# Two decoder layers: self-attention, masked cross-attention and mixture-of-experts feed-forward

A Trainium2 kernel in raw Bass, and a series of changes to it. Each change is traced through the code, then its result is given.

The kernel runs 16 batches through two layers, one batch and layer (an item) per round, and each round overlaps three items: cross-attention of item t, the experts of item t − 1, and the keys, values and self-attention of item t + 1. A planner, `Plan` with `weave`, builds one global list of steps from several queues, using a timing model, target places and the dependencies kept in `x.of`. Each engine then emits its own steps in list order: the PE does the matmuls, VectorE and ScalarE drain PSUM banks in two rings, GpSimd does row work, and the sync queue issues DMAs. Ordering across engines comes from semaphore waits, many of them on a step's own ring number or on the steps in `x.of`, such as `d_made`, `d_read`, `a_made` and `kc_moved`. Buffers such as `ctxT`, `k_hi`, `kc` and the two `mid` tiles are rewritten for later items.

## The inputs

The reference program's inputs, by name, type and shape:

~~~text
x: float32 [16, 256, 128]
ctx_1024: float32 [16, 1601, 128]
mask_BxSxS_ik0: int32 [16, 256, 256]
mask_BxSxS2_if1: int32 [16, 256, 1601]
L0_xattn_sa_wq: float32 [128, 128]
L0_xattn_sa_bq: float32 [128]
L0_xattn_sa_wk: float32 [128, 128]
L0_xattn_sa_bk: float32 [128]
L0_xattn_sa_wv: float32 [128, 128]
L0_xattn_sa_bv: float32 [128]
L0_xattn_sa_wo: float32 [128, 128]
L0_xattn_sa_bo: float32 [128]
L0_xattn_ca_wq: float32 [128, 128]
L0_xattn_ca_bq: float32 [128]
L0_xattn_ca_wk: float32 [128, 128]
L0_xattn_ca_bk: float32 [128]
L0_xattn_ca_wv: float32 [128, 128]
L0_xattn_ca_bv: float32 [128]
L0_xattn_ca_wo: float32 [128, 128]
L0_xattn_ca_bo: float32 [128]
L0_xattn_ln1_g: float32 [128]
L0_xattn_ln1_b: float32 [128]
L0_xattn_ln2_g: float32 [128]
L0_xattn_ln2_b: float32 [128]
L0_xattn_ln3_g: float32 [128]
L0_xattn_ln3_b: float32 [128]
L0_xattn_router_w: float32 [128, 8]
L0_xattn_router_b: float32 [8]
L0_xattn_e_w1: float32 [8, 128, 512]
L0_xattn_e_b1: float32 [8, 512]
L0_xattn_e_w2: float32 [8, 512, 128]
L0_xattn_e_b2: float32 [8, 128]
L1_xattn_norm1_w: float32 [128]
L1_xattn_norm2_w: float32 [128]
L1_xattn_norm3_w: float32 [128]
L1_xattn_sa_wq: float32 [128, 128]
L1_xattn_sa_wk: float32 [128, 128]
L1_xattn_sa_wv: float32 [128, 128]
L1_xattn_sa_wo: float32 [128, 128]
L1_xattn_ca_wq: float32 [128, 128]
L1_xattn_ca_wk: float32 [128, 128]
L1_xattn_ca_wv: float32 [128, 128]
L1_xattn_ca_wo: float32 [128, 128]
L1_xattn_gate_w: float32 [8, 128]
L1_xattn_exp_w1: float32 [8, 512, 128]
L1_xattn_exp_w2: float32 [8, 128, 512]
L1_xattn_sh_w1: float32 [512, 128]
L1_xattn_sh_w2: float32 [128, 512]
~~~

## The kernel

This version passes the check below. Parts that the changes do not touch are left out, as marked.

~~~python
from contextlib import ExitStack
from dataclasses import dataclass, field
import numpy as np
import concourse.bass as bass
from concourse import mybir
F32 = mybir.dt.float32
F32R = mybir.dt.float32r
BF16 = mybir.dt.bfloat16
I32 = mybir.dt.int32
U32 = mybir.dt.uint32
ALU = mybir.AluOpType
ACT = mybir.ActivationFunctionType
AX = mybir.AxisListType.X
B, S, D, SK = 16, 256, 128, 1601
H, HD = 16, 8
P = 128
QT = S // P
HG = 4
NG = H // HG
GR = HG * HD
QROWS = 3 * GR
HP = 32
ROWS = 3 * HD
MROW = ROWS
VW = HD + 1
VCOLS = H * VW
VPAD = HP - VW
E0, E1, FF, TOPK = 8, 8, 512, 2
NF = FF // P
EPS = 1e-5
BIG = 2.0 ** 100
SCALE = float(1.0 / np.sqrt(np.float32(HD)))
KT = 13
KP = 7
BANK = 512
KEYS = 401
TAIL = 68
CHUNKS = SK // BANK
EXPERT_SLOTS = 2
LAST = 2 * B
def spans(n, step):
    return [(a, min(step, n - a)) for a in range(0, n, step)]
def wide(ap, n):
    return ap.unsqueeze(1).to_broadcast([ap.shape[0], n, ap.shape[1]])
# ... lines 45 to 66 left out
COST = {"SC": 0.2, "WV": 0.47, "MC": 0.1, "MS": 0.35, "SS": 0.35, "WS": 0.9, "QP": 0.9, "KC": 0.7, "VC": 0.75,
        "EF": 0.87, "ES": 0.9, "OT": 0.5, "OPT": 0.3, "OPM": 0.45, "XT": 0.3, "EBT": 0.3, "EBM": 0.45, "RT": 0.2,
        "NC": 0.3, "NS": 0.3, "SV": 0.55}
LATER = {"XT": 1.5, "RM1": 1.5, "LN1": 1.5, "RM2": 3.5, "LN2": 4.0, "OT": 2.0, "OPT": 1.5, "OPM": 1.0, "RT": 3.0,
         "R2": 3.0, "R3": 3.0, "EBT": 1.5, "EBM": 1.0, "NS": 1.5, "ML": 8.0}
D_RING = ("QP", "SV", "MS", "NS", "MC", "NC", "OT", "OPM", "KC", "VC", "RT", "EBM", "ES")
A_RING = ("XT", "SS", "WS", "SC", "OPT", "EBT", "EF")
def cost_of(item):
    if isinstance(item, list):
        return sum(cost_of(x) for x in item)
    return item.k0 if item.kind == "PAUSE" else COST.get(item.kind, 0.05)
def spaced(steps):
    return [(x, cost_of(x) + (0 if isinstance(x, list) else LATER.get(x.kind, 0))) for x in steps]
DVE_US = {"QP": 0.62, "KC": 0.98, "VC": 0.52, "SV": 0.37, "MS": 0.6, "NS": 0.33, "NC": 0.33, "MC": (0.6, 0.65), "OT": 0.5,
          "OPM": 0.34, "RT": (0.6, 1.4), "EBM": 0.34, "ES": 0.31, "NR": 0.2, "LN1": 1.0, "RM1": 0.7, "MK": 0.8, "R2": 1.8,
          "R3": 1.6}
ACT_US = {"SC": 0.495, "SS": 0.495, "WS": 0.29, "XT": 0.29, "OPT": 0.29, "EF": (0.72, 0.5), "EBT": 0.27, "WV": 0.29}
POOL_US = {"LN2": 3.1, "RM2": 1.5, "RS": 0.75}
FILL = {"QP": 0.87, "KC": 0.68, "VC": 0.74, "SV": 0.5, "MS": 0.32, "NS": 0.22, "NC": 0.22, "MC": 0.1, "OT": 0.45,
        "OPM": 0.43, "RT": 0.1, "EBM": 0.43, "ES": 0.9, "SC": (0.09, 0.3), "SS": 0.32, "WS": 0.87, "XT": 0.22, "OPT": 0.22,
        "EF": 0.87, "EBT": 0.2, "WV": 0.43, "LX": 3.0, "CL": 8.0, "KD": 10.0, "ML": 8.0, "EL": 4.0, "ST": 3.0}
SHAPES = {"SC": ("RR", "FR"), "MC": "RR", "MS": "FR", "SS": "FR", "WV": "CC", "WS": "CC"}
PE_OUT, IN_PE, PASS, TURN, TABLE, SPLIT = 0.2, 0.13, 0.1, 0.1, 1.3, 2.1
WAVE, MASK, TWO_WAVES = 0.004, 0.215, 0.33
BANKS = 7
BY_READER = {"OPM": ("x_in", "mid", "stored"), "EBM": ("xe",), "ES": ("xe", "comb"), "MC": ("mask",)}
LENGTH = (145, 160)
class Model:
    def __init__(self, other=None):
        self.pe, self.dve, self.act, self.pool = (other.pe, other.dve, other.act, other.pool) if other else (0, 0, 0, 0)
        self.banks = list(other.banks) if other else [0] * BANKS
        self.table, self.shape = (other.table, other.shape) if other else (ACT.Exp, "F")
        self.splits = list(other.splits) if other else [0] * 4
        self.ready, self.older, self.held = {}, other, []
    def when(self, step):
        model = self
        while model:
            if id(step) in model.ready:
                return model.ready[id(step)]
            model = model.older
        return 0
    def cost(self, table, x):
        us = table.get(x.kind, 0.05)
        return us[x.l] if isinstance(us, tuple) else us
    def place(self, x):
        taken = {n for y in x.beat[:x.beat.index(x)] for n in y.banks} if x.led else ()
        return [min((n for n in range(BANKS) if n not in taken), key=lambda n: max(self.pe, self.banks[n]))]
    def read(self, x, kind, second):
        made, idle = self.pe + PE_OUT, 0
        if kind in D_RING:
            second = max(second, self.splits[0]) if kind == "QP" else second
            idle = max(0, second - max(self.dve, made))
            self.dve = max(self.dve, made, second) + (0.3 if kind == "MC" and x.c == CHUNKS else self.cost(DVE_US, x))
            done = self.dve + PASS
            for n in x.banks:
                self.banks[n] = done + IN_PE
            if kind == "QP":
                self.pool = done = max(self.pool, done) + SPLIT
                self.splits = self.splits[1:] + [done]
        elif kind in A_RING:
            table = ACT.Gelu if kind == "EF" and x.l == 0 else ACT.Exp
            drain = self.cost(ACT_US, x)
            drain = drain - 0.21 if kind == "SC" and x.last else drain
            if kind in ("EF", "SC", "SS") and table != self.table:
                drain, self.table = drain + TABLE, table
            self.act = max(self.act, made) + drain
            done = self.act + PASS
            if kind == "EF" and x.l == 1:
                self.dve = max(self.dve, done) + 0.6
                done = self.dve + PASS
            self.banks[x.banks[0]] = done + IN_PE
        else:
            done = self.pe
            if x.last:
                self.act = max(self.act, made) + self.cost(ACT_US, x)
                done = self.act + PASS
        self.ready[id(x)] = done + IN_PE
        return idle
    def add(self, x):
        by_reader = BY_READER.get(x.kind, ())
        first = max([self.when(y) for n, y in x.of.items() if y is not None and n not in by_reader], default=0)
        second = max([self.when(y) for n, y in x.of.items() if y is not None and n in by_reader], default=0)
        if x.kind in D_RING or x.kind in A_RING or x.kind == "WV":
            x.banks = [] if x.kind == "WV" else self.place(x)
            begin = max([self.pe, first] + [self.banks[n] for n in x.banks])
            shapes = SHAPES.get(x.kind, "FF")
            shapes = shapes[x.l] if isinstance(shapes, tuple) else shapes
            begin += TURN if not x.led and shapes[0] != self.shape else 0
            idle = begin - self.pe
            first_wave = shapes[1] == "R" and self.shape == "R"
            self.shape = shapes[1]
            if x.kind == "MC":
                n = [y for y in x.beat if y.kind == "MC"].index(x)
                self.pe = begin + (WAVE if n % HG else 0.22 + (0.1 if first_wave else 0))
            elif x.kind in ("SC", "MS", "SS"):
                self.pe = begin + (MASK if shapes[0] == "F" else 0)
                n = x.beat.index(x)
                self.held = (self.held if n else []) + [x]
                for n in x.banks:
                    self.banks[n] = 1e9
                if x is not [y for y in x.beat if y.kind != "MC"][-1]:
                    return idle
                more = TURN if shapes[0] == "F" else 0.1 if first_wave and not x.led else 0
                idle += more
                self.pe += more + TWO_WAVES
                held, self.held = self.held, []
                for y in held:
                    idle += self.read(y, y.kind, second)
                return idle
            else:
                self.pe = begin + self.cost(FILL, x)
            return idle + self.read(x, x.kind, second)
        if x.kind in POOL_US:
            self.pool = max(self.pool, self.pe, first) + self.cost(POOL_US, x)
            self.ready[id(x)] = self.pool + IN_PE
            return 0
        if x.kind in DVE_US:
            idle = max(0, first - max(self.dve, self.pe))
            self.dve = max(self.dve, first) + self.cost(DVE_US, x)
            self.ready[id(x)] = self.dve + IN_PE + (0.9 if x.kind in ("LN1", "RM1") else 0)
            return idle
        self.ready[id(x)] = max(self.pe, first) + self.cost(FILL, x)
        return 0
NEAR, AHEAD, SOON, MOST, SLACK = 0.05, 30.0, 0.3, 4, 6
def weave(plan, length, *lists):
    model = plan.model
    queues = []
    for begin, end, steps in lists:
        timed = spaced(steps)
        total, done, queue = sum(cost for _, cost in timed), 0.0, []
        for x, cost in timed:
            place = length * (begin + (end - begin) * (done + cost_of(x) / 2) / total)
            if isinstance(x, list) or x.kind != "PAUSE":
                queue.append((place, x if isinstance(x, list) else [x]))
            done += cost
        queues.append(queue[::-1])
    pending = {id(x) for queue in queues for _, piece in queue for x in piece}
    pending |= {id(x) for group in plan.groups for x in group} | {id(x) for x in plan.follow}
    out = []
    def put(steps):
        for x in list(steps):
            model.add(x)
            pending.discard(id(x))
            out.append(x)
            if x.kind != "MC" and x.beat and x is x.beat[-1]:
                free = [n for n in range(BANKS) if model.banks[n] <= model.pe + SOON and
                        not any(n in y.banks for y in x.beat)]
                more = plan.pull(model, pending, min(MOST, len(free)))
                x.beat.extend(more)
                for y in more:
                    y.beat, y.led = x.beat, True
                    model.add(y)
                    pending.discard(id(y))
                    out.append(y)
    def follow():
        while plan.follow and (plan.follow[0].kind == "NR" or model.when(plan.follow[0].of["nr"]) <= model.pe + SOON):
            put([plan.follow.pop(0)])
    while any(queues):
        follow()
        soonest = min(queue[-1][0] for queue in queues if queue)
        best = None
        for which, queue in enumerate(queues):
            if not queue or queue[-1][0] > soonest + AHEAD:
                continue
            place, piece = queue[-1]
            own = {id(x) for x in piece}
            if any(id(y) in pending - own for x in piece for y in x.of.values()):
                continue
            trial = Model(model)
            idle = sum(trial.add(x) for x in piece)
            if best is None or idle + NEAR * place < best[0]:
                best = idle + NEAR * place, which
        if best is None:
            steps = [plan.follow.pop(0)] if plan.follow else beat_of(plan.pull(model, pending, MOST, True))
            put(steps)
            continue
        _, piece = queues[best[1]].pop()
        put(piece)
        if piece[0].kind == "SC" and plan.behind(piece[0]):
            follow()
            steps = plan.pull(model, pending, MOST)
            if steps:
                put(beat_of(steps))
    return out
def beat_of(steps):
    for n, x in enumerate(steps):
        x.beat, x.led = steps, n > 0
    return steps
def key_tiles(x):
    return [2 * x.i, 2 * x.i + 1] if not x.last else [2 * x.i]
class Plan:
    def __init__(self):
        self.at = {}
        self.waiting, self.groups, self.follow, self.pulled = [], [], [], 0
        self.model = Model()
    def make(self, kind, needs="", **more):
        step = Step(kind, **more)
        step.of = {name: self.at[name] for name in needs.split() if name in self.at}
        return step
    def put(self, name, *args, **more):
        step = self.make(*args, **more)
        self.at[name] = step
        return step
    def pause(self, us):
        return [Step("PAUSE", k0=us)]
    def loads(self, l, p, batch):
        return [self.put("x_in", "LX", "x_in_read", l=l, batch=batch), self.put("ctx", "CL", "ctx_read", batch=batch)]
    def self_masks(self, p, batch):
        out = []
        for i in range(2):
            out += self.mask(p, i, batch)
            self.at["mself"] = out[-1]
            if "ss" in self.at:
                out[-1].of["ss"] = self.at["ss"]
        return out
    def cross_masks(self, p, batch):
        out = []
        for i in range(2, 7):
            out += self.mask(p, i, batch)
            self.at["mcross", p] = out[-1]
        return out
    def mask(self, p, i, batch):
        load = self.put("words", "ML", p=p, i=i, batch=batch)
        if "mask" in self.at:
            load.of["mask"] = self.at["mask"]
        return [load, self.put("mask", "MK", "words", p=p, i=i)]
    def self_attention(self, l, p):
        out = []
        if l:
            out += [self.put("rms", "RM1", "x_in", l=l, role="s", i=8, p=p),
                    self.put("normed", "RM2", "rms", l=l, role="s", i=8, p=p)]
        xt = self.put("xs", "XT", "normed" if l else "x_in", l=l, role="s", p=p)
        out.append(xt)
        if not l:
            out.append(self.put("x_in", "RS", "xs x_in", l=l, role="s", p=p))
        for c in range(2):
            out.append(self.put(("qs", c), "QP", "xs", l=l, i=0, c=c, p=p))
            out.append(self.put(("ks", c), "QP", "xs", l=l, i=1, c=c, p=p))
        out.append(self.put("vs", "SV", "xs", l=l, p=p))
        out += self.pause(5.0)
        for g in range(NG + 1):
            for pair in (2, 0):
                steps = []
                for j in (pair, pair + 1) if g < NG else ():
                    steps.append(self.put("ms", "MS", l=l, p=p, g=g, j=j))
                    steps[-1].of.update(qs=self.at["qs", g // 2], ks=self.at["ks", g // 2])
                    if l:
                        steps[-1].of["mself"] = self.at["mself"]
                if g:
                    for j in (2 - pair, 3 - pair):
                        steps.append(self.put("ss", "SS", l=l, p=p, g=g - 1, j=j))
                        steps[-1].of["ns"] = self.at["ns", g - 1]
                out.append(beat_of(steps))
            out += self.pause(1.5)
            if g < NG:
                out.append(self.put(("ns", g), "NS", "ms", l=l, p=p, g=g))
            if g:
                out.append(self.put("ws", "WS", "ss vs", l=l, p=p, g=g - 1))
        out += self.pause(1.5)
        for i in range(QT):
            out.append(self.put("ots", "OT", "ws", l=l, role="s", i=i, p=p))
        out.append(self.put("opts", "OPT", "ots", l=l, role="s", p=p))
        out.append(self.put(("mid", p), "OPM", "opts x_in", l=l, role="s", p=p))
        self.at["x_in_read"] = self.at["mid", p]
        mid = self.at["mid", p]
        if l:
            first = self.put("rms", "RM1", l=l, role="s", i=9, p=p)
            first.of["x"] = mid
            out += [first, self.put("normed", "RM2", "rms", l=l, role="s", i=9, p=p)]
        else:
            first = self.put("lns", "LN1", l=l, role="s", i=2, p=p)
            first.of["x"] = mid
            out += [first, self.put("normed", "LN2", "lns", l=l, role="s", i=2, p=p)]
        out.append(self.put("xc", "XT", "normed", l=l, role="c", p=p))
        if not l:
            out.append(self.put(("mid", p), "RS", "xc normed", l=l, role="c", p=p))
        for c in range(2):
            out.append(self.put(("qc", p, c), "QP", "xc", l=l, i=2, c=c, p=p))
        return out
    def keys(self, l, p):
        out = []
        for c, (k0, kn) in enumerate(spans(SK, KEYS)):
            step = self.put("kl", "KC", "ctx", l=l, c=c, k0=k0, kn=kn, p=p)
            if c == 0:
                step.of.update({("moved", g): self.at.get(("moved", g)) for g in range(NG)})
            out.append(step)
        return out
    def values(self, l, p):
        out = []
        for i in range(0, KT, 3):
            out.append(self.put(("vc", p), "VC", "ctx", l=l, i=i, last=i == 12, p=p))
        self.at["ctx_read"] = out[-1]
        return out
    def move_keys(self, g):
        return [self.put(("moved", g), "KD", "kl sc", g=g)]
    def maxima(self, t):
        l, p = t // B, t % 2
        for g in range(NG):
            out = [self.put("mc", "MC", l=l, p=p, g=g, i=qt, j=j, c=c, k0=c * BANK, kn=BANK)
                   for qt in range(QT) for c in range(CHUNKS) for j in (2, 3, 0, 1)]
            out += [self.put("mc", "MC", l=l, p=p, g=g, j=j, c=CHUNKS, k0=SK - TAIL, kn=TAIL) for j in (2, 3, 0, 1)]
            out[0].of.update(q=self.at["qc", p, g // 2], moved=self.at["moved", g])
            if l:
                out[0].of["mask"] = self.at["mcross", p]
            out.append(self.put("nr", "NR", "mc", l=l, p=p, g=g))
            out.append(self.put(("nc", p, g), "NC", "nr", l=l, p=p, g=g))
            self.groups.append(out)
    def pull(self, model, pending, most, late=False):
        out = []
        while len(out) < most and self.groups:
            x = self.groups[0][0]
            needs = [y for name, y in x.of.items() if name != "mask"]
            if any(id(y) in pending for y in x.of.values()):
                break
            if not late and any(model.when(y) > model.pe + SOON for y in needs):
                break
            out.append(self.groups[0].pop(0))
            self.pulled += 1
            if self.groups[0][0].kind == "NR":
                self.follow += self.groups.pop(0)
        return out
    def behind(self, x):
        steps = QT * HG * CHUNKS + HG
        return self.pulled < steps * (self.batch * NG + x.g + 1 + (x.i + 1) / (KP - 1.5)) - SLACK
    def scores(self, l, p, g, kp):
        kn = P if kp < KP - 1 else SK - 12 * P
        steps = []
        for j in range(HG):
            sc = self.put("sc", "SC", l=l, p=p, g=g, i=kp, j=j, kn=kn, last=kp == KP - 1)
            if kp == j == 0:
                sc.of["nc"] = self.at["nc", p, g]
                if l:
                    sc.of["mask"] = self.at["mcross", p]
            steps.append(sc)
        sums, self.waiting = self.waiting, []
        for kt in key_tiles(sc):
            step = self.make("WV", l=l, p=p, g=g, i=kp, j=kt, kn=kn, last=kt == KT - 1)
            step.of["sc"] = sc
            if kt == 0:
                step.of["vc"] = self.at["vc", p]
            if step.last:
                self.at["wv"] = step
            self.waiting.append(step)
        return beat_of(steps) + sums
    def attention(self, t):
        out = []
        for g in range(NG):
            for kp in range(KP):
                out.append(self.scores(t // B, t % 2, g, kp))
            if t + 1 < LAST:
                out += self.move_keys(g)
        return out
    def first_maxima(self):
        out = []
        while self.groups[0][0].g == 0:
            out += beat_of(self.pull(self.model, (), MOST, True))
            if self.follow:
                out += self.follow
                self.follow = []
        for x in out:
            self.model.add(x)
        return out
    def last_sums(self):
        out, self.waiting = self.waiting, []
        return out
    def output(self, l, p):
# ... lines 433 to 436 left out
        return out
    def experts(self, l, p):
        count = E0 if l == 0 else E1 + 1
        out = []
        for e in range(2):
            out += self.load_expert(l, e, 0) + self.load_expert(l, e, 1)
        out += self.output(l, p)
        if l == 0:
            out += [self.put("lne", "LN1", "xe", l=l, role="e", i=4, p=p),
                    self.put("xe", "LN2", "lne", l=l, role="e", i=4, p=p)]
            out.append(self.put("xeT", "XT", "xe", l=l, role="e", p=p))
        else:
            out += [self.put("rme", "RM1", "xe", l=l, role="e", i=10, p=p),
                    self.put("normed_e", "RM2", "rme", l=l, role="e", i=10, p=p)]
            out.append(self.put("xeT", "XT", "normed_e", l=l, role="e", p=p))
        out.append(self.put("rt", "RT", "xeT", l=l, p=p))
        if l == 0:
            out.append(self.put("rt", "R2", "rt", l=l, p=p))
        out.append(self.put("comb", "R3", "rt", l=l, p=p))
        if l == 0:
            out.append(self.put("ebt", "EBT", "comb", l=l, p=p))
            out.append(self.put("xe", "EBM", "ebt xe", l=l, p=p))
        if l == 0:
            for e in range(0, count, 2):
                piece = self.hidden(l, p, e)
                if e:
                    piece += self.expert_out(l, p, e - 1)
                    piece += self.load_expert(l, e + 1, 1)
                piece += self.hidden(l, p, e + 1)
                for one in (e, e + 1):
                    piece += self.load_expert(l, one + 2, 0) if one + 2 < count else []
                piece += self.expert_out(l, p, e)
                piece += self.load_expert(l, e + 2, 1) if e + 2 < count else []
                out.append(piece)
            out += self.expert_out(l, p, count - 1)
            return out + [self.put("lne", "LN1", "xe", l=l, role="e", i=6, p=p),
                          self.put("xe", "LN2", "lne", l=l, role="e", i=6, p=p)]
        for e in range(count + 1):
            if e < count:
                out.append(self.hidden(l, p, e))
                out += self.load_expert(l, e + 2, 0) if e + 2 < count else []
            if e:
                out += self.expert_out(l, p, e - 1)
                out += self.load_expert(l, e + 1, 1) if e + 1 < count else []
        return out
# ... lines 482 to 489 left out
    def expert_out(self, l, p, e):
# ... lines 491 to 499 left out
        return out
    def load_expert(self, l, e, part):
        step = self.put(("load", part, e), "EL", l=l, i=e, j=part)
        step.of["free"] = self.at.get(("free", part, e % EXPERT_SLOTS))
        return [step]
    def store(self, p, batch):
        return [self.put(("stored", p), "ST", "xe", p=p, batch=batch)]
def numbered(order):
# ... lines 508 to 510 left out
    for x in order:
# ... lines 512 to 522 left out
        elif x.kind == "EL":
            x.slot = x.i % EXPERT_SLOTS
            x.c = loaded.get((x.j, x.slot), 0)
            loaded[x.j, x.slot] = x.c + 1
        elif x.kind == "WV":
            x.c = groups
            groups += x.last
        elif x.kind == "EF" and x.l == 1:
            x.j, tanhs = tanhs, tanhs + 1
        x.of = {k: v for k, v in x.of.items() if v is not None and id(v) in place}
        assert all(place[id(v)] < place[id(x)] for v in x.of.values()), (x.kind, [v.kind for v in x.of.values()])
    return order
def round_of(plan, t):
    side = []
    if t >= 1:
        side += [(0.045, 0.97, plan.experts((t - 1) // B, (t - 1) % 2)),
                 (0.97, 0.98, plan.store((t - 1) % 2, (t - 1) % B))]
    if t + 1 < LAST:
        l, p, b = (t + 1) // B, (t + 1) % 2, (t + 1) % B
        if t < 0:
            side += [(0.0, 0.02, plan.loads(l, p, b))]
        side += [(0.02, 0.2, plan.keys(l, p)), (0.2, 0.6, plan.values(l, p)),
                 (0.03, 0.62, plan.self_attention(l, p))]
        if l == 1:
            side += [(0.02, 0.62, plan.cross_masks(p, b))]
    if t + 2 < LAST:
        l, p, b = (t + 2) // B, (t + 2) % 2, (t + 2) % B
        side += [(0.64, 0.66, plan.loads(l, p, b))]
        if l == 1:
            side += [(0.66, 0.95, plan.self_masks(p, b))]
    if t + 1 < LAST:
        attended = plan.attention(t) if t >= 0 else []
        if t < 0:
            for g in range(NG):
                side += [(0.5, 0.52, plan.move_keys(g))]
        plan.maxima(t + 1)
    elif t < LAST:
        attended = plan.attention(t)
    plan.batch = t
    if t < 0:
        return weave(plan, LENGTH[0], *side) + plan.first_maxima()
    if t == LAST:
        sums = plan.last_sums()
        for x in sums:
            plan.model.add(x)
        return sums + weave(plan, LENGTH[1], *side)
    return weave(plan, LENGTH[t // B], (0, 1, attended), *side)
NAMES = ("d_made", "d_read", "a_made", "a_read", "sums_made", "sums_read", "qx_split", "q_made", "maxima_made",
         "ln_step", "ln_var", "ln_root", "ln_scaled", "scaled", "rm_var", "rm_root", "rm_done", "rt_step", "rt_read", "rt_first",
         "rt_exp", "rt_second", "rt_gate", "rt_done", "bias_added", "silu_done", "key_high", "rows_inverted",
         "masks_made", "x_loaded", "ctx_loaded", "words_loaded")
MOVES = HG * 3
class Count:
    def __init__(self, sem):
        self.sem, self.n = sem, 0
    def mark(self, instruction):
        instruction.then_inc(self.sem, 1)
        self.n += 1
def nth(x):
    return x.n + 1
def in_ring(x):
    return x.ring + 1
def head_rows(j, n):
    return slice(HP * j, HP * j + n)
def probs_of(T, x):
    return T["probs_c"][(x.g * KP + x.i) % 2]
# ... lines 589 to 606 left out
def tile_of(T, x):
    return T["banks"][x.banks[0]][:]
def chunk_maxima(pe, T, M, x):
    for y in x.beat:
# ... lines 611 to 614 left out
        if "q" in y.of:
            pe.wait_ge(M["q_made"], nth(y.of["q"]))
            pe.wait_ge(M["kc_moved", y.g], 16 * MOVES * y.of["moved"].c)
        tile, rows = tile_of(T, y), head_rows(y.j, HP)
        for n, qt in enumerate([y.i] if y.c < CHUNKS else range(QT)):
            last = pe.matmul(tile[:, n * y.kn:(n + 1) * y.kn], T["qc"][y.p][rows, y.g, qt * P:(qt + 1) * P],
                             T["kc"][rows, y.g, y.k0:y.k0 + y.kn], start=True, stop=True)
        last.then_inc(M["d_made"], 1)
def tensor_program(pe, T, M, order):
    for x in order:
# ... lines 625 to 637 left out
        elif x.kind == "QP":
            source = T["xT_c" if x.i == 2 else "xT_s"]
            pe.wait_ge(M["a_read"], in_ring(x.of["xc" if x.i == 2 else "xs"]))
            for n in range(2):
                last = pe.matmul(tile[:, n * S:(n + 1) * S], T["w_pad"][:, x.l, x.i, 2 * x.c + n, :], source[:],
                                 start=True, stop=True)
            last.then_inc(M["d_made"], 1)
        elif x.kind == "SV":
            pe.wait_ge(M["a_read"], in_ring(x.of["xs"]))
            for kt in range(QT):
                last = pe.matmul(tile[:, kt * VCOLS:(kt + 1) * VCOLS], T["xT_s"][:, kt * P:(kt + 1) * P],
                                 T["w_val"][:, x.l, 0, :], start=True, stop=True)
            last.then_inc(M["d_made"], 1)
        elif x.kind in ("MS", "SS"):
            maxima = [y for y in x.beat if y.kind == "MS"]
# ... lines 653 to 670 left out
            for half in range(2):
                some = slice(half * P, (half + 1) * P)
                for y in maxima:
# ... lines 674 to 676 left out
                    if half == 1:
                        last.then_inc(M["d_made"], 1)
                for y in scores:
                    rows = head_rows(y.j, HP)
# ... lines 681 to 685 left out
        elif x.kind in ("NS", "NC"):
# ... lines 687 to 692 left out
            for qt in range(QT):
                last = pe.transpose(tile[:, qt * P:(qt + 1) * P], maxima[:, qt, :], T["ident"][:])
            last.then_inc(M["d_made"], 1)
        elif x.kind == "WS":
            pe.wait_ge(M["a_read"], in_ring(x.of["ss"]))
# ... lines 698 to 734 left out
        elif x.kind == "WV":
# ... lines 736 to 740 left out
            if "sc" in x.of:
                pe.wait_ge(M["a_read"], in_ring(x.of["sc"]))
            acc = T["sums"][:, x.g % 2 * S:(x.g % 2 + 1) * S]
            half = x.j % 2 * S
# ... lines 745 to 750 left out
        elif x.kind == "OT":
# ... lines 752 to 758 left out
            for g in range(NG):
                last = pe.transpose(tile[:, g * P:(g + 1) * P], sums[:, g, x.i * P:(x.i + 1) * P], T["ident"][:])
            last.then_inc(M["d_made"], 1)
        elif x.kind == "OPT":
            pe.wait_ge(M["d_read"], in_ring(x.of["ots" if x.role == "s" else "otc"]))
# ... lines 764 to 766 left out
        elif x.kind == "OPM":
            pe.wait_ge(M["a_read"], in_ring(x.of["opts" if x.role == "s" else "optc"]))
            for qt in range(QT):
                last = pe.matmul(tile[:, qt * D:(qt + 1) * D], T["oT_" + x.role][:, qt * P:(qt + 1) * P],
                                 T["w_out"][:, x.l, int(x.role == "e"), :], start=True, stop=True)
            last.then_inc(M["d_made"], 1)
        elif x.kind == "KC":
            if "ctx" in x.of:
                pe.wait_ge(M["ctx_loaded"], 16 * nth(x.of["ctx"]))
            pe.matmul(tile[:, 0:x.kn], T["w_key"][:, x.l, :], T["ctxT"][:, x.k0:x.k0 + x.kn], start=True,
                      stop=True).then_inc(M["d_made"], 1)
        elif x.kind == "VC":
            for n, (k0, kn) in enumerate(spans(SK, P)[x.i:x.i + 3]):
                last = pe.matmul(tile[0:kn, n * VCOLS:(n + 1) * VCOLS], T["ctxT"][:, k0:k0 + kn], T["w_val"][:, x.l, 1, :],
                                 start=True, stop=True)
            last.then_inc(M["d_made"], 1)
        elif x.kind == "RT":
            pe.wait_ge(M["a_read"], in_ring(x.of["xeT"]))
            for qt in range(QT):
                last = pe.matmul(tile[:, qt * E0:(qt + 1) * E0], T["xT_e"][:, qt * P:(qt + 1) * P],
                                 T["router"][:, x.l, :], start=True, stop=True)
            last.then_inc(M["d_made"], 1)
        elif x.kind == "EBT":
            pe.wait_ge(M["rt_done"], nth(x.of["comb"]))
# ... lines 791 to 793 left out
        elif x.kind == "EBM":
            pe.wait_ge(M["a_read"], in_ring(x.of["ebt"]))
            for qt in range(QT):
                last = pe.matmul(tile[:, qt * D:(qt + 1) * D], T["combT"][:, qt * P:(qt + 1) * P], T["b_eo"][:],
                                 start=True, stop=True)
            last.then_inc(M["d_made"], 1)
        elif x.kind == "EF":
            load = x.of["load"]
            if x.c == 0:
                pe.wait_ge(M["expert_loaded", 0, load.slot], 16 * (load.c + 1))
            for half in range(2):
                f = 2 * x.c + half
# ... lines 806 to 808 left out
        elif x.kind == "ES":
            load, hid = x.of["load"], T["hidden"][x.i % 2]
            if x.c == 0:
                pe.wait_ge(M["expert_loaded", 1, load.slot], 16 * (load.c + 1))
                if x.l == 0:
                    pe.wait_ge(M["a_read"], in_ring(x.of["hidden"]))
                else:
                    pe.wait_ge(M["silu_done"], x.of["hidden"].j + 1)
            for f in range(NF):
                last = pe.matmul(tile[:, 0:D], hid[:, f, x.c * P:(x.c + 1) * P],
                                 T["w_back"][load.slot][:, f * D:(f + 1) * D], start=f == 0, stop=f == NF - 1)
            last.then_inc(M["d_made"], 1)
def sum_of(T, x):
    return T["q_sum"][x.n % 4 // 2][:, 2 * (x.n % 2):2 * (x.n % 2) + 2, :]
def vector_program(dve, T, M, order):
    ln, rt = Count(M["ln_step"]), Count(M["rt_step"])
    for x in order:
        tile = tile_of(T, x) if x.kind in D_RING else None
        rows = T["rows"]
        if x.kind in D_RING:
            dve.wait_ge(M["d_made"], in_ring(x))
        if x.kind == "QP":
            if x.n >= 4:
# ... lines 832 to 902 left out
        elif x.kind == "KC":
            high, low = T["k_hi"][:, x.k0:x.k0 + x.kn], T["k_lo"][:, x.k0:x.k0 + x.kn]
            bias = T["b_k"][:, x.l:x.l + 1]
            for made in x.of.values():
                if made.kind == "KD":
                    dve.wait_ge(M["kc_moved", made.g], 16 * MOVES * made.c)
            dve.tensor_scalar(high, tile[:, 0:x.kn], bias, None, ALU.add).then_inc(M["key_high"], 1)
            dve.wait_ge(M["key_high"], nth(x))
            dve.scalar_tensor_tensor(out=low, in0=tile[:, 0:x.kn], scalar=bias, in1=high.bitcast(F32), op0=ALU.add,
                                     op1=ALU.subtract).then_inc(M["d_read"], 1)
        elif x.kind == "VC":
# ... lines 914 to 916 left out
            dve.tensor_tensor(values.rearrange("p (k v) -> p k v", k=w),
                              tile[0:kn, 0:w * VCOLS].rearrange("p (k v) -> p k v", k=w),
                              wide(T["b_val"][0:kn, x.l, 1, :], w), ALU.add).then_inc(M["d_read"], 1)
        elif x.kind == "MK":
            dest = mask_tile(T, x)
# ... lines 922 to 1085 left out
                                               ALU.mult))
            pool.wait_ge(scaled.sem, scaled.n)
            pool.tensor_tensor(tmp[:], tmp[:], wide(T["rows"][:, x.i, :], QT), ALU.mult).then_inc(M["rm_done"], 1)
def sync_program(sp, T, M, order, t, out):
    for x in order:
        if x.kind == "LX":
            source = out if x.l else t["x"]
            if "x_in_read" in x.of:
                sp.wait_ge(M["d_read"], in_ring(x.of["x_in_read"]))
            sp.dma_start(T["x_in"][:], source[bass.ds(x.batch, 1)].rearrange("a (q p) d -> (a p) q d", p=P)
                         ).then_inc(M["x_loaded"], 16)
        elif x.kind == "CL":
            if "ctx_read" in x.of:
                sp.wait_ge(M["d_made"], in_ring(x.of["ctx_read"]))
            sp.dma_start(T["ctxT"][:], t["ctxT"][bass.ds(x.batch, 1)].rearrange("a p n -> (a p) n")
                         ).then_inc(M["ctx_loaded"], 16)
        elif x.kind == "KD":
            sp.wait_ge(M["d_read"], in_ring(x.of["kl"]))
            if "sc" in x.of:
                sp.wait_ge(M["a_made"], in_ring(x.of["sc"]))
            for j in range(HG):
                head = x.g * GR + j * HD
                for part, source in enumerate((T["k_hi"], T["k_lo"], T["k_hi"])):
                    rows = slice(HP * j + part * HD, HP * j + (part + 1) * HD)
                    sp.dma_start(T["kc"][rows, x.g, :].bitcast(F32), source[head:head + HD, :].bitcast(F32)
                                 ).then_inc(M["kc_moved", x.g], 16)
        elif x.kind == "ML":
# ... lines 1113 to 1115 left out
            if "mask" in x.of:
                sp.wait_ge(M["masks_made"], nth(x.of["mask"]))
            sp.dma_start(view, mask_source(t, x.i, bass.ds(x.batch, 1))).then_inc(M["words_loaded"], 16)
        elif x.kind == "EL":
            if "free" in x.of:
                sp.wait_ge(M["d_made" if x.j else "a_made"], in_ring(x.of["free"]))
            sp.dma_start(T["w_back" if x.j else "w_in"][x.slot][:],
                         t["experts"][x.l * E0 + x.i, :, x.j * FF:(x.j + 1) * FF]
                         ).then_inc(M["expert_loaded", x.j, x.slot], 16)
        elif x.kind == "ST":
            wait_made(sp, M, x.of["xe"])
            sp.dma_start(out[bass.ds(x.batch, 1)].rearrange("a (q p) d -> (a p) q d", p=P), T["xe"][x.p][:]
                         ).then_inc(M["stored"], 16)
    for g in range(NG):
        moved = [x for x in order if x.kind == "KD" and x.g == g]
        if moved:
            sp.wait_ge(M["kc_moved", g], 16 * MOVES * len(moved))
    for kind, name in (("LX", "x_loaded"), ("CL", "ctx_loaded"), ("ML", "words_loaded"), ("ST", "stored")):
        count = sum(x.kind == kind for x in order)
        if count:
            sp.wait_ge(M[name], 16 * count)
MASK_FULL = SK // P
def mask_tile(T, x):
# ... lines 1139 to 1153 left out
def build(nc, t, out):
    with ExitStack() as ctx:
        program(ctx, nc, t, out)
def program(ctx, nc, t, out):
    pe, dve, act, pool, sp = nc.tensor, nc.vector, nc.scalar, nc.gpsimd, nc.sync
    def sb(name, shape, dtype=F32):
        return ctx.enter_context(nc.sbuf_tensor(name, shape, dtype))
    def psum(name, shape):
        return ctx.enter_context(nc.psum_tensor(name, shape, F32))
    def pair(name, shape, dtype=F32):
        return [sb(f"{name}{n}", shape, dtype) for n in range(2)]
    T = {
# ... lines 1166 to 1198 left out
    M = {name: ctx.enter_context(nc.semaphore(name)) for name in NAMES + ("stored",)}
    for g in range(NG):
        M["kc_moved", g] = ctx.enter_context(nc.semaphore(f"kc_moved{g}"))
    for n in range(EXPERT_SLOTS):
        for part in range(2):
            M["expert_loaded", part, n] = ctx.enter_context(nc.semaphore(f"expert_loaded{part}{n}"))
    set_up, cleared, placed, keys_zeroed = (ctx.enter_context(nc.semaphore(n)) for n in ("set_up", "cleared", "placed", "keys_zeroed"))
# ... lines 1206 to 1208 left out
    for name in loads:
        sp.dma_start(T[name][:], t[name]).then_inc(set_up, 16)
    for n, name in enumerate(("causal_q", "causal_k")):
        sp.dma_start(T["probs_c"][n][:, 0:QT, 0:S], t[name]).then_inc(set_up, 16)
    for l in range(2):
        sp.dma_start(w_split[l], t["w_split"][:, l]).then_inc(set_up, 16)
    for tile in (T["b_pad"], T["low_rows"], T["w_pad"], T["nm_s"], T["nm_c"]):
        dve.memset(tile[:], 0.0)
# ... lines 1217 to 1221 left out
    dve.wait_ge(cleared, 1)
    dve.wait_ge(set_up, 16 * (len(loads) + 4))
    dve.tensor_copy(T["causal_q"][:], T["probs_c"][0][:, 0:QT, 0:S])
    dve.tensor_copy(T["causal_k"][:], T["probs_c"][1][:, 0:QT, 0:S])
# ... lines 1226 to 1231 left out
    copied.then_inc(cleared, 1)
    sp.wait_ge(cleared, 1)
    moves = 0
    for j in range(HG):
        for part in range(3):
            rows = slice(HP * j + part * HD, HP * j + (part + 1) * HD)
            sp.dma_start(T["b_pad"][rows], t["b_q"][part * GR + j * HD:part * GR + (j + 1) * HD]).then_inc(placed, 16)
        for which, part in ((0, 2), (1, 1)):
            rows = slice(HP * j + part * HD, HP * j + (part + 1) * HD)
            sp.dma_start(T["low_rows"][rows, which:which + 1], T["q_sum"][0][0:HD, 0, 0:1]).then_inc(placed, 16)
        moves += 5
    for l in range(2):
        sp.dma_start(T["b_pad"][MROW:P:HP, l, 1, :], T["q_sum"][0][0:HG, 0, 0:NG]).then_inc(placed, 16)
        moves += 1
    pool.memset(T["kc"][:].bitcast(F32), 0.0).then_inc(keys_zeroed, 1)
    sp.wait_ge(keys_zeroed, 1)
    sp.wait_ge(cleared, 2)
    for g in range(NG):
        sp.dma_start(T["kc"][MROW:P:HP, g, :].bitcast(F32), T["k_hi"][0:HG, :].bitcast(F32)).then_inc(placed, 16)
        moves += 1
    sp.wait_ge(placed, 16 * moves)
    def restart():
        nc.all_engine_barrier()
        for n, sem in enumerate(M.values()):
            (sp, pool, act, dve)[n % 4].sem_clear(sem)
        nc.all_engine_barrier()
    def run(order):
        tensor_program(pe, T, M, order)
        vector_program(dve, T, M, order)
        scalar_program(act, T, M, order)
        pool_program(pool, T, M, order)
        sync_program(sp, T, M, order, t, out)
# ... lines 1264 to 1271 left out
def kernel(**inputs):
# ... lines 1273 to 1276 left out
    def layer(n):
        return lambda name: a[f"L{n}_xattn_{name}"]
    l0, l1 = layer(0), layer(1)
    zero = np.zeros(D, f32)
    def values(w):
        padded = np.zeros((D, H, VW), f32)
        padded[:, :, :HD] = w.reshape(D, H, HD)
        return padded.reshape(D, VCOLS)
# ... lines 1285 to 1288 left out
    def thrice(w):
        return np.repeat(w.reshape(D, NG, 1, GR), 3, axis=2).reshape(D, NG, QROWS)
    def row_bias(b):
        return np.tile(b.reshape(NG, GR).T, (3, 1))
    tri = np.tril(np.ones((S, S), bool))
    causal = np.where(tri, f32(0), f32(-BIG)).astype(f32)
    def tiles(m):
        return m.reshape(QT, P, S).transpose(1, 0, 2)
    def expert(w1, w2):
        return np.concatenate([w1, w2.reshape(NF, P, D).transpose(1, 0, 2).reshape(P, NF * D)], axis=1)
    w1s = [l0("e_w1")[e] for e in range(E0)] + [l1("exp_w1")[e].T for e in range(E1)] + [l1("sh_w1").T]
    w2s = [l0("e_w2")[e] for e in range(E0)] + [l1("exp_w2")[e].T for e in range(E1)] + [l1("sh_w2").T]
    arrays = {
# ... lines 1302 to 1308 left out
        "head_sel": np.tile(np.kron(np.eye(HG, dtype=f32), np.ones((HD, 1), f32)), (3, 1)),
# ... lines 1310 to 1338 left out
    t = {k: nc.dram_tensor(f"in_{k}", v.shape, mybir.dt.from_np(v.dtype), kind="ExternalInput").ap()
         for k, v in arrays.items()}
    out = nc.dram_tensor("out_x", (B, S, D), F32, kind="ExternalOutput").ap()
# ... lines 1342 to 1345 left out
~~~

## The check

Each version is built for the chip and then run in the instruction-level simulator with its race detector on. The run must end, and the outputs must be finite and agree with the reference within bounds. A version can fail by a data race (a PSUM bank conflict among them), a semaphore race, a deadlock, NaN or inf, wrong values, a read of memory that it has not written, or a refusal by the build. The simulator fills memory that was never written with NaN and refuses most reads of bytes that still belong to an earlier tile.

## Change 1, to the kernel above

~~~diff
--- before.py
+++ after.py
@@ -88,7 +88,9 @@
 SHAPES = {"SC": ("RR", "FR"), "MC": "RR", "MS": "FR", "SS": "FR", "WV": "CC", "WS": "CC"}
 PE_OUT, IN_PE, PASS, TURN, TABLE, SPLIT = 0.2, 0.13, 0.1, 0.1, 1.3, 2.1
 WAVE, MASK, TWO_WAVES = 0.004, 0.215, 0.33
+STRETCH, ENOUGH = 3.41, 1.3
 BANKS = 7
+DENSE = {"RT": 0.3, "EBT": 0.1, "EBM": 0.1}
 BY_READER = {"OPM": ("x_in", "mid", "stored"), "EBM": ("xe",), "ES": ("xe", "comb"), "MC": ("mask",)}
 LENGTH = (145, 160)
 class Model:
@@ -97,6 +99,7 @@
         self.banks = list(other.banks) if other else [0] * BANKS
         self.table, self.shape = (other.table, other.shape) if other else (ACT.Exp, "F")
         self.splits = list(other.splits) if other else [0] * 4
+        self.clock, self.stretch, self.work = (other.clock, other.stretch, other.work) if other else (1.0, STRETCH, 0.0)
         self.ready, self.older, self.held = {}, other, []
     def when(self, step):
         model = self
@@ -105,6 +108,24 @@
                 return model.ready[id(step)]
             model = model.older
         return 0
+    def run(self, begin, us, work):
+        while begin >= self.stretch:
+            self.clock = 1.0 if self.work >= ENOUGH else 0.5
+            self.stretch, self.work = self.stretch + STRETCH, 0.0
+        now = begin
+        while us > 0:
+            part = min(us, (self.stretch - now) * self.clock)
+            self.work += work * part / us
+            work -= work * part / us
+            us -= part
+            now += part / self.clock
+            if us > 1e-9:
+                now = self.stretch
+                self.clock = 1.0 if self.work >= ENOUGH else 0.5
+                self.stretch, self.work = self.stretch + STRETCH, 0.0
+            else:
+                break
+        return now
     def cost(self, table, x):
         us = table.get(x.kind, 0.05)
         return us[x.l] if isinstance(us, tuple) else us
@@ -157,9 +178,9 @@
             self.shape = shapes[1]
             if x.kind == "MC":
                 n = [y for y in x.beat if y.kind == "MC"].index(x)
-                self.pe = begin + (WAVE if n % HG else 0.22 + (0.1 if first_wave else 0))
+                self.pe = self.run(begin, WAVE if n % HG else 0.22 + (0.1 if first_wave else 0), 0.053)
             elif x.kind in ("SC", "MS", "SS"):
-                self.pe = begin + (MASK if shapes[0] == "F" else 0)
+                self.pe = self.run(begin, MASK, MASK) if shapes[0] == "F" else begin
                 n = x.beat.index(x)
                 self.held = (self.held if n else []) + [x]
                 for n in x.banks:
@@ -168,13 +189,14 @@
                     return idle
                 more = TURN if shapes[0] == "F" else 0.1 if first_wave and not x.led else 0
                 idle += more
-                self.pe += more + TWO_WAVES
+                self.pe = self.run(self.pe, more + TWO_WAVES, 0.053 * len(self.held))
                 held, self.held = self.held, []
                 for y in held:
                     idle += self.read(y, y.kind, second)
                 return idle
             else:
-                self.pe = begin + self.cost(FILL, x)
+                us = self.cost(FILL, x)
+                self.pe = self.run(begin, us, us * DENSE.get(x.kind, 1.0))
             return idle + self.read(x, x.kind, second)
         if x.kind in POOL_US:
             self.pool = max(self.pool, self.pe, first) + self.cost(POOL_US, x)
@@ -532,6 +554,8 @@
         x.of = {k: v for k, v in x.of.items() if v is not None and id(v) in place}
         assert all(place[id(v)] < place[id(x)] for v in x.of.values()), (x.kind, [v.kind for v in x.of.values()])
     return order
+WHEN = [{"experts": (0.3, 1.0), "keys": (0.049, 0.375), "values": (0.21, 0.706), "self": (0.01, 0.692), "load": (0.398, 0.739), "context": (0.914, 0.924)},
+        {"experts": (0.114, 0.97), "keys": (0.124, 0.276), "values": (0, 0.439), "self": (0.029, 0.786), "load": (0.507, 0.886), "context": (0.775, 0.876), "cross masks": (0.283, 0.787), "self masks": (0.764, 0.88)}]
 def round_of(plan, t):
     side = []
     if t >= 1:
~~~

This change adds a `run` method that models a variable PE clock to `Model`, uses it for `self.pe`, and defines a table `WHEN` that nothing reads yet. Two things are to be checked: whether `run` ends with a finite time for every `begin` that `add` passes, and whether in the resulting order the `d_made` wait of `CL` on `ctx_read` covers every `KC` read of `ctxT`.

`add` passes `run` a `begin` taken from `self.pe`, ready times and `self.banks[n]`, whose only huge value is the 1e9 of a held beat. `place` skips the banks in `taken`, and the last step of a beat calls `read` for every held step, which puts `done + IN_PE` back. `weave` hands beats over whole, so no `begin` is 1e9. The first loop of `run` advances 3.41 per pass; the second can take at least 1.7 on its second pass, and no `us` exceeds 0.9. Both end.

The four `KC` fill 0.02 to 0.2 of a round and the five `VC` 0.2 to 0.6, so at length 145 the last ones are placed at 25.7 and 81.2. `weave` skips heads beyond `soonest + AHEAD`: while the last `KC` is unplaced, nothing past 55.7 is taken. At length 160 the figures are 28.4, 58.4 and 89.6. The last `VC` therefore follows on the PE, where matmuls complete in program order (the Trainium skill, "TensorE: Matmul & The Clock Gate"), and the `d_made` count for `ctx_read` covers every `KC`.

Verdict: it passes the check.

Result: the version passed the check.

## Change 2, on top of change 1

This one passes the check and is taken as given; a later change starts from it.

~~~diff
--- before.py
+++ after.py
@@ -92,7 +92,7 @@
 BANKS = 7
 DENSE = {"RT": 0.3, "EBT": 0.1, "EBM": 0.1}
 BY_READER = {"OPM": ("x_in", "mid", "stored"), "EBM": ("xe",), "ES": ("xe", "comb"), "MC": ("mask",)}
-LENGTH = (145, 160)
+LENGTH = (145.1, 143.0)
 class Model:
     def __init__(self, other=None):
         self.pe, self.dve, self.act, self.pool = (other.pe, other.dve, other.act, other.pool) if other else (0, 0, 0, 0)
@@ -209,7 +209,7 @@
             return idle
         self.ready[id(x)] = max(self.pe, first) + self.cost(FILL, x)
         return 0
-NEAR, AHEAD, SOON, MOST, SLACK = 0.05, 30.0, 0.3, 4, 6
+NEAR, AHEAD, SOON, MOST, SLACK = 0.0485, 53.3, 0.42, 4, 4
 def weave(plan, length, *lists):
     model = plan.model
     queues = []
@@ -264,7 +264,8 @@
             continue
         _, piece = queues[best[1]].pop()
         put(piece)
-        if piece[0].kind == "SC" and plan.behind(piece[0]):
+        scores = [x for x in piece if x.kind == "SC"]
+        if scores and plan.behind(scores[-1]):
             follow()
             steps = plan.pull(model, pending, MOST)
             if steps:
@@ -291,8 +292,10 @@
         return step
     def pause(self, us):
         return [Step("PAUSE", k0=us)]
-    def loads(self, l, p, batch):
-        return [self.put("x_in", "LX", "x_in_read", l=l, batch=batch), self.put("ctx", "CL", "ctx_read", batch=batch)]
+    def load_x(self, l, batch):
+        return [self.put("x_in", "LX", "x_in_read", l=l, batch=batch)]
+    def load_context(self, batch):
+        return [self.put("ctx", "CL", "ctx_read kl", batch=batch)]
     def self_masks(self, p, batch):
         out = []
         for i in range(2):
@@ -379,8 +382,11 @@
             out.append(self.put(("vc", p), "VC", "ctx", l=l, i=i, last=i == 12, p=p))
         self.at["ctx_read"] = out[-1]
         return out
-    def move_keys(self, g):
-        return [self.put(("moved", g), "KD", "kl sc", g=g)]
+    def move_keys(self, t, g):
+        step = self.put(("moved", g), "KD", "kl", g=g)
+        if t >= 0:
+            step.of["sc"] = self.at["sc", g]
+        return [step]
     def maxima(self, t):
         l, p = t // B, t % 2
         for g in range(NG):
@@ -414,7 +420,7 @@
         kn = P if kp < KP - 1 else SK - 12 * P
         steps = []
         for j in range(HG):
-            sc = self.put("sc", "SC", l=l, p=p, g=g, i=kp, j=j, kn=kn, last=kp == KP - 1)
+            sc = self.put(("sc", g), "SC", l=l, p=p, g=g, i=kp, j=j, kn=kn, last=kp == KP - 1)
             if kp == j == 0:
                 sc.of["nc"] = self.at["nc", p, g]
                 if l:
@@ -435,9 +441,9 @@
         for g in range(NG):
             for kp in range(KP):
                 out.append(self.scores(t // B, t % 2, g, kp))
-            if t + 1 < LAST:
-                out += self.move_keys(g)
         return out
+    def moves(self, t):
+        return [self.move_keys(t, g)[0] for g in range(NG)]
     def first_maxima(self):
         out = []
         while self.groups[0][0].g == 0:
@@ -559,26 +565,27 @@
 def round_of(plan, t):
     side = []
     if t >= 1:
-        side += [(0.045, 0.97, plan.experts((t - 1) // B, (t - 1) % 2)),
-                 (0.97, 0.98, plan.store((t - 1) % 2, (t - 1) % B))]
+        begin, end = WHEN[(t - 1) // B]["experts"]
+        side += [(begin, end, plan.experts((t - 1) // B, (t - 1) % 2)),
+                 (end, end + 0.01, plan.store((t - 1) % 2, (t - 1) % B))]
     if t + 1 < LAST:
         l, p, b = (t + 1) // B, (t + 1) % 2, (t + 1) % B
+        when = WHEN[l]
         if t < 0:
-            side += [(0.0, 0.02, plan.loads(l, p, b))]
-        side += [(0.02, 0.2, plan.keys(l, p)), (0.2, 0.6, plan.values(l, p)),
-                 (0.03, 0.62, plan.self_attention(l, p))]
+            side += [(0.0, 0.02, plan.load_x(l, b) + plan.load_context(b))]
+        side += [(*when["keys"], plan.keys(l, p)), (*when["values"], plan.values(l, p)),
+                 (*when["self"], plan.self_attention(l, p))]
         if l == 1:
-            side += [(0.02, 0.62, plan.cross_masks(p, b))]
+            side += [(*when["cross masks"], plan.cross_masks(p, b))]
     if t + 2 < LAST:
         l, p, b = (t + 2) // B, (t + 2) % 2, (t + 2) % B
-        side += [(0.64, 0.66, plan.loads(l, p, b))]
+        when = WHEN[l]
+        side += [(*when["load"], plan.load_x(l, b)), (*when["context"], plan.load_context(b))]
         if l == 1:
-            side += [(0.66, 0.95, plan.self_masks(p, b))]
+            side += [(*when["self masks"], plan.self_masks(p, b))]
     if t + 1 < LAST:
         attended = plan.attention(t) if t >= 0 else []
-        if t < 0:
-            for g in range(NG):
-                side += [(0.5, 0.52, plan.move_keys(g))]
+        side += [(0.27 if t >= 0 else 0.5, 1.01 if t >= 0 else 0.52, plan.moves(t))]
         plan.maxima(t + 1)
     elif t < LAST:
         attended = plan.attention(t)
@@ -1119,8 +1126,9 @@
             sp.dma_start(T["x_in"][:], source[bass.ds(x.batch, 1)].rearrange("a (q p) d -> (a p) q d", p=P)
                          ).then_inc(M["x_loaded"], 16)
         elif x.kind == "CL":
-            if "ctx_read" in x.of:
-                sp.wait_ge(M["d_made"], in_ring(x.of["ctx_read"]))
+            for name in ("ctx_read", "kl"):
+                if name in x.of:
+                    sp.wait_ge(M["d_made"], in_ring(x.of[name]))
             sp.dma_start(T["ctxT"][:], t["ctxT"][bass.ds(x.batch, 1)].rearrange("a p n -> (a p) n")
                          ).then_inc(M["ctx_loaded"], 16)
         elif x.kind == "KD":
~~~

## Change 3, to the kernel above

~~~diff
--- before.py
+++ after.py
@@ -392,7 +392,7 @@
         kn = P if kp < KP - 1 else SK - 12 * P
         steps = []
         for j in range(HG):
-            sc = self.put("sc", "SC", l=l, p=p, g=g, i=kp, j=j, kn=kn, last=kp == KP - 1)
+            sc = self.put(("sc", g), "SC", l=l, p=p, g=g, i=kp, j=j, kn=kn, last=kp == KP - 1)
             if kp == j == 0:
                 sc.of["nc"] = self.at["nc", p, g]
                 if l:
~~~

This change stores each score step in `plan.at` under `("sc", g)` instead of `"sc"`. Two things are to be checked: whether each `WV` still waits on `a_read` for the score step whose `probs_c` it reads, and whether each `KD` from `move_keys` still carries an `sc` entry, so that `sync_program` waits on `a_made` before overwriting `kc`.

`put` still returns the step, and `scores` links it directly with `step.of["sc"] = sc`. The `WV` branch waits with `pe.wait_ge(M["a_read"], in_ring(x.of["sc"]))`, which never consults `plan.at`. The new key leaves that wait intact.

`move_keys` asks for `"kl sc"`, and `make` keeps a name only `if name in self.at`. No step is stored under `"sc"` any more, so a `KD` carries `kl` alone, `if "sc" in x.of` is false, and `sync` omits the `a_made` wait. Its place after the scores in the list synchronises nothing across engines.

In round 0 there are no experts, stores or mask loads, and the loads sit at 0.64. Group 0's `KD` is therefore `sync`'s first step, with one wait: `d_read` for the last `KC`. That proves the PE finished through that `KC`, placed at 25.7 of 145. Group 0's `kp` 6 scores are placed near 32, behind it on the PE. No semaphore orders their reads of `kc` before the 12 DMAs that overwrite group 0: a data race.

Verdict: it fails with a data race.

Result: the version failed with a data race.

~~~text
RaceCondition: Single-core race (core 0)
WRITE(kc) without proper synchronization with prior op READ(kc) which is PE instruction #305, but this WRITE is only synchronized with PE instructions through #294. The current op is SDMA packets on HWDGE queue of SP (qSPDynamicHW) engines 0,1,2,3,4,5,6,7 (#95 on engine 0).
Prior Instruction I-682 :  PE Matmult wait:S[d_read]>=92 out=[dt.float32@b1_set:[[512, 128], [1, 256]]] in=[dt.float32r@qc0_set:[[1024, 32], [1, 256]], dt.float32r@kc_set+768:[[6404, 32], [1, 128]]] start_tensor_calc=True stop_tensor_calc=True tile_size=(32, 128) tile_position=(0, 0) 
[cut]
~~~

## Change 4, on top of change 2

~~~diff
--- before.py
+++ after.py
@@ -92,7 +92,7 @@
 BANKS = 7
 DENSE = {"RT": 0.3, "EBT": 0.1, "EBM": 0.1}
 BY_READER = {"OPM": ("x_in", "mid", "stored"), "EBM": ("xe",), "ES": ("xe", "comb"), "MC": ("mask",)}
-LENGTH = (145.1, 143.0)
+LENGTH = (145, 160)
 class Model:
     def __init__(self, other=None):
         self.pe, self.dve, self.act, self.pool = (other.pe, other.dve, other.act, other.pool) if other else (0, 0, 0, 0)
@@ -209,7 +209,7 @@
             return idle
         self.ready[id(x)] = max(self.pe, first) + self.cost(FILL, x)
         return 0
-NEAR, AHEAD, SOON, MOST, SLACK = 0.0485, 53.3, 0.42, 4, 4
+NEAR, AHEAD, SOON, MOST, SLACK = 0.05, 30.0, 0.3, 4, 6
 def weave(plan, length, *lists):
     model = plan.model
     queues = []
@@ -295,7 +295,7 @@
     def load_x(self, l, batch):
         return [self.put("x_in", "LX", "x_in_read", l=l, batch=batch)]
     def load_context(self, batch):
-        return [self.put("ctx", "CL", "ctx_read kl", batch=batch)]
+        return [self.put("ctx", "CL", "ctx_read", batch=batch)]
     def self_masks(self, p, batch):
         out = []
         for i in range(2):
@@ -560,8 +560,10 @@
         x.of = {k: v for k, v in x.of.items() if v is not None and id(v) in place}
         assert all(place[id(v)] < place[id(x)] for v in x.of.values()), (x.kind, [v.kind for v in x.of.values()])
     return order
-WHEN = [{"experts": (0.3, 1.0), "keys": (0.049, 0.375), "values": (0.21, 0.706), "self": (0.01, 0.692), "load": (0.398, 0.739), "context": (0.914, 0.924)},
-        {"experts": (0.114, 0.97), "keys": (0.124, 0.276), "values": (0, 0.439), "self": (0.029, 0.786), "load": (0.507, 0.886), "context": (0.775, 0.876), "cross masks": (0.283, 0.787), "self masks": (0.764, 0.88)}]
+WHEN = [{"experts": (0.045, 0.97), "keys": (0.02, 0.2), "values": (0.2, 0.6), "self": (0.03, 0.62), "load": (0.64, 0.66),
+         "context": (0.64, 0.66)},
+        {"experts": (0.045, 0.97), "keys": (0.02, 0.2), "values": (0.2, 0.6), "self": (0.03, 0.62), "load": (0.64, 0.66),
+         "context": (0.64, 0.66), "cross masks": (0.02, 0.62), "self masks": (0.66, 0.95)}]
 def round_of(plan, t):
     side = []
     if t >= 1:
@@ -1126,9 +1128,8 @@
             sp.dma_start(T["x_in"][:], source[bass.ds(x.batch, 1)].rearrange("a (q p) d -> (a p) q d", p=P)
                          ).then_inc(M["x_loaded"], 16)
         elif x.kind == "CL":
-            for name in ("ctx_read", "kl"):
-                if name in x.of:
-                    sp.wait_ge(M["d_made"], in_ring(x.of[name]))
+            if "ctx_read" in x.of:
+                sp.wait_ge(M["d_made"], in_ring(x.of["ctx_read"]))
             sp.dma_start(T["ctxT"][:], t["ctxT"][bass.ds(x.batch, 1)].rearrange("a p n -> (a p) n")
                          ).then_inc(M["ctx_loaded"], 16)
         elif x.kind == "KD":
~~~

This change returns `LENGTH`, the `weave` constants and the `WHEN` windows to the earlier figures, and removes `kl` from the dependencies and waits of `CL`. Two things are to be checked: whether every `KC` read of `ctxT` is complete when the waits before `CL` are met, and whether each separately listed `KD` follows the last `SC` that reads its group of `kc`.

The restored windows give `keys` 0.02 to 0.2 and `values` 0.2 to 0.6. With four equal `KC` and five equal `VC`, the last ones are placed at 25.7 and 81.2 for length 145, and at 28.4 and 89.6 for 160. `weave` takes no head beyond `soonest + AHEAD`, so while the last `KC` is unplaced the limit is 55.7 or 58.4. The last `VC` always follows. `load_context` for the next item is called after `values`, so `ctx_read` is that `VC`. PE matmuls complete in program order; once `d_made` reaches its count, every `KC` has finished reading `ctxT`, and `kl` adds nothing.

`scores` still files each `SC` under `("sc", g)`, and `plan.moves(t)` runs after `plan.attention(t)`. `self.at["sc", g]` is thus the step with `kp` 6 and `j` 3 of that group in this round. `weave` keeps the `KD` out of the list while that step is pending, and `sync_program` waits on `a_made` for its ring number. In-order completion covers the other 27 `SC` of the group, so `kc` is overwritten only after its readers.

Verdict: it passes the check.

Result: the version passed the check.

## Change 5, on top of change 1

~~~diff
--- before.py
+++ after.py
@@ -209,7 +209,7 @@
             return idle
         self.ready[id(x)] = max(self.pe, first) + self.cost(FILL, x)
         return 0
-NEAR, AHEAD, SOON, MOST, SLACK = 0.05, 30.0, 0.3, 4, 6
+NEAR, AHEAD, SOON, MOST, SLACK = 0.0485, 53.3, 0.42, 4, 4
 def weave(plan, length, *lists):
     model = plan.model
     queues = []
@@ -554,8 +554,6 @@
         x.of = {k: v for k, v in x.of.items() if v is not None and id(v) in place}
         assert all(place[id(v)] < place[id(x)] for v in x.of.values()), (x.kind, [v.kind for v in x.of.values()])
     return order
-WHEN = [{"experts": (0.3, 1.0), "keys": (0.049, 0.375), "values": (0.21, 0.706), "self": (0.01, 0.692), "load": (0.398, 0.739), "context": (0.914, 0.924)},
-        {"experts": (0.114, 0.97), "keys": (0.124, 0.276), "values": (0, 0.439), "self": (0.029, 0.786), "load": (0.507, 0.886), "context": (0.775, 0.876), "cross masks": (0.283, 0.787), "self masks": (0.764, 0.88)}]
 def round_of(plan, t):
     side = []
     if t >= 1:
~~~

This change alters `NEAR`, `AHEAD`, `SOON` and `SLACK`, which steer the order `weave` picks, and deletes the unread table `WHEN`. Two things are to be checked: whether the last `KC` still precedes the last `VC`, so that the `d_made` wait of `CL` covers all reads of `ctxT`, and whether `output` still reads `mid` before `self_attention` rewrites that tile.

At length 145 the last of four `KC` in 0.02 to 0.2 is placed at 25.7, and the last of five `VC` in 0.2 to 0.6 at 81.2. While that `KC` is unplaced, `weave` takes no head beyond 25.7 + 53.3 = 79.0. At length 160 the limit is 28.4 + 53.3 = 81.7 against 89.6. The last `VC` still follows, PE matmuls complete in program order, and the `d_made` wait of `CL` covers every `KC` read.

Both `OPM` steps that use a `mid` tile drain on VectorE in list order. In layer 0 that of `self_attention` is placed at 74.8, out of reach while any head lies below 21.5. `output` stands behind four `EL` in a list that begins at 6.5, and its `OPM` is placed near 22; its first input, the last `WV`, comes with the round's first `SC` piece. The two `OT`, `OPT`, `OPM` chains share kinds, so bank and turn terms agree, and the output's inputs pass the modelled engines first. No more idle at a lower place gives the smaller `idle + NEAR * place`. The deleted `WHEN` had no reader.

Verdict: it passes the check.

Result: the version passed the check.

## Change 6, on top of change 5

~~~diff
--- before.py
+++ after.py
@@ -209,7 +209,7 @@
             return idle
         self.ready[id(x)] = max(self.pe, first) + self.cost(FILL, x)
         return 0
-NEAR, AHEAD, SOON, MOST, SLACK = 0.0485, 53.3, 0.42, 4, 4
+NEAR, AHEAD, SOON, MOST, SLACK = 0.05, 30.0, 0.3, 4, 6
 def weave(plan, length, *lists):
     model = plan.model
     queues = []
@@ -435,9 +435,9 @@
         for g in range(NG):
             for kp in range(KP):
                 out.append(self.scores(t // B, t % 2, g, kp))
-            if t + 1 < LAST:
-                out += self.move_keys(g)
         return out
+    def moves(self, t):
+        return [self.move_keys(t, g)[0] for g in range(NG)]
     def first_maxima(self):
         out = []
         while self.groups[0][0].g == 0:
~~~

This change restores the earlier `weave` constants, takes the `move_keys` call out of `attention`, and adds a method `moves` that calls `move_keys(t, g)`. Two things are to be checked: whether each round still emits one `KD` per group, so that `kc` receives the next batch's keys, and whether the `kc_moved` count that `chunk_maxima` waits for belongs to the keys it reads.

For t ≥ 0, `attention` held the only call of `move_keys`. It now returns score pieces alone, and `round_of` still calls `plan.move_keys(g)` only under `if t < 0`. Nothing calls `moves`. The whole program therefore has four `KD`, all in round −1, and `kc` keeps the keys of item 0 (layer 0, batch 0). `KC` still fills `k_hi` and `k_lo` for items 1 to 31, but no DMA carries them on.

Each group's single `KD` adds 12 × 16 = 192 to `kc_moved`. `maxima` takes `self.at["moved", g]`, which stays that `KD`, so the wait in `chunk_maxima` is met long before and guards nothing newer. No step hangs. Maxima and scores of items 1 to 31 both use item 0's keys, so the softmax stays finite while its weights are wrong, in every batch by the second layer.

The diff has a second fault: `moves` passes two arguments to `move_keys(self, g)`, a `TypeError` if run. It is never run, so the build completes and the wrong outputs are what appears.

Verdict: it gives wrong values.

Result: the version gave wrong values.

~~~text
output 0 (16, 256, 128): relative error 2.250e-01 (under 2e-2 is asked for); farthest at (0, 231, 20): 3.1836838722229004 for 0.4640042781829834
~~~
